# A change to a kernel

A Trainium2 kernel in raw Bass. Each change is traced through the code before it is run; then its result is given, and at the end why.

## The inputs

From the reference program:

~~~python
kernel_name = 'mk_adaln_ffn_d1_seqx_r2_033c92'
~~~

The reference program's inputs, by name, type and shape:

~~~text
x: float32 [32, 128, 2048]
condB_codebook: float32 [32]
L0_cond_weight: float32 [2048, 2048]
L0_cond_scale_log: float32 [2048, 16, 1]
L0_cond_lora_A: float32 [64, 2048]
L0_cond_lora_B: float32 [2048, 64]
L0_ffn_W_base: float32 [2048, 2048]
L0_ffn_b_base: float32 [2048]
L0_ffn_A_w: float32 [16, 2048]
L0_ffn_B_w: float32 [2048, 16]
L0_ffn_router_w: float32 [8, 2048]
L0_ffn_cores: float32 [8, 16, 16]
~~~

## The kernel

This version passes the check below. Parts that the changes do not touch are left out, as marked.

~~~python
import numpy as np
from contextlib import ExitStack
import concourse.bass as bass
import concourse.mybir as mybir
F32 = mybir.dt.float32
F32R = mybir.dt.float32r
I32 = mybir.dt.int32
U8 = mybir.dt.uint8
ALU = mybir.AluOpType
ACT = mybir.ActivationFunctionType
AXX = mybir.AxisListType.X
D = 2048
H = D // 2
NB = 16
NQ = 2 * NB
NT = 32
NE = 8
NR = 16
XW = NE + NR
DX = D + XW
NC = 32
NJ = NC - 1
NP = 7
NV = NJ - NP
NA, MK = NP - 1, NV - 1
SPARE_AT = (0, 3, 6, 10, 13, 16, 19)
FIRST_AT, EARLY_AT = (1, 3, 5, 8, 11, 14, 17), (0, 1, 3, 6, 10, 13, 16)
NORM_AT, SPLIT_EVERY = 8, 6
GROUP = (4, 4, 4, 4)
FINAL_ROW = NB * GROUP[0] - NB // 2
CUT = (0, 384, 768, 1152, 1664, DX)
NCH = 5
GROW = float(2.0 ** 100)
FULL = 255.0
NG = len(GROUP)
FIRST = tuple(sum(GROUP[:g]) for g in range(NG + 1))
GC_BEFORE = tuple(NCH * sum(n - 1 for n in GROUP[1:max(g, 1)]) for g in range(NG))
LAST = NG - 1
N0 = GROUP[0]
NMAX = max(GROUP)
NF, FINAL_WHOLE, FINAL_LEVELS = 5, 2, (2, 5, 6)
UNTIL_TOKENS, UNTIL_WEIGHTS = (16, 24, 32), (0, 18.5, 26.5, 32)
RAW = 2 * NMAX + 3
HIGH = 2 * NMAX
NM = 5
NS = NB * NCH
RING = 6
AHEAD = 3
ACT_CHUNKS, DVE_CHUNKS = (0, 1, 2), (3, 4)
PER_SLOT = tuple(len(range(p, NT, 3)) for p in range(3))
# ... lines 51 to 57 stand in the diff
NDELTA = 16 * len(QUAD)
NARROW, NDS = 4, 3
UNITS = NDELTA + NARROW
BOOK_LAG, BOOK_TWICE = 5, 15
PAIRS = NT // 2
HX = DX // 2
# ... lines 64 to 70 stand in the diff
         (7, 0), (2, 2), (2, 1), (2, 0), (4, 2), (4, 1), (4, 0))
NPR = len(ORDER)
OPERANDS_AT = (1, 2, 3, 4, 5)
AMONG_FORMED = {(2 * NCH - 1, 1): 0, (2 * NCH - 1, 2): 1}
LOW_AT, PAIR_AT = (40, 43, 56, 59), (104, 121)
SECOND = (506, 4)
SW = 680
SPLIT_SW, REST = 340, HX - SW
CHAIN_AT = (512 - SPLIT_SW, 3 * 512 - SPLIT_SW)
MIX = (("prod", 1), ("prod", 2), ("rest", 0, 0), ("prod", 6), ("prod", 5), ("rest", 0, 1), ("prod", 7), ("prod", 3),
       ("rest", 1, 0), ("prod", 4), ("rest", 1, 1))
MIX_START = (("prod", 1), ("prod", 2), ("rest", 0, 0), ("rest", 0, 1), ("prod", 6), ("prod", 5), ("rest", 1, 0), ("prod", 7),
             ("prod", 3), ("rest", 1, 1), ("prod", 4))
MIX_END = (("prod", 1), ("rest", 0, 0), ("prod", 5), ("prod", 6), ("rest", 0, 1), ("prod", 3), ("prod", 7), ("rest", 1, 0),
           ("prod", 2), ("prod", 4), ("rest", 1, 1))
MIXED = (1, 2)
MIX_FIRST, MIX_LAST = 1, PAIRS - 1
MIX_OF = {p: MIX_START if p == MIX_FIRST else MIX_END if p == MIX_LAST else MIX for p in range(MIX_FIRST, MIX_LAST + 1)}
NMIX = MIX_LAST - MIX_FIRST + 1
SUM_SLOT = {4: 0, 6: 1, 5: 2, 3: 3}
SPREAD_AT, SPREAD_HIGH_AT = ((0, 0), (0, 2), (1, 0)), ((0, 1), (0, 3), (0, 4), (1, 1))
SPREAD_LOW, SPREAD_LOW_AT = (0, 1, 2, 3), ((0, 5), (0, 6), (1, 1), (1, 2))
HIGH_SPLIT_AT = {1: {3: (16, 20), 7: (18, 22, 17), 9: (19, 21, 23)}, 2: {3: (24,), 7: (26, 25, 27)}}
LOW_SPLIT_AT = {1: {4: (16, 20), 7: (18, 22)}, 2: {4: (24,), 7: (26,), 9: (25,), 10: (27,)}}
LOW_SPLIT_LATER = {2: (17, 19, 21, 23), 3: ()}
SPARE_RAW = {1: (3, 4, 2), 2: (0, 1, 10)}
SPLITS = {1: tuple(range(8, 16)), 2: (16, 20, 18, 22, 17, 19, 21, 23), 3: (24, 26, 25, 27, 28, 29, 30, 31)}
SPLIT_POS = {q: 8 * (g - 1) + k for g, qs in SPLITS.items() for k, q in enumerate(qs)}
VECTOR_SPLITS = (17, 19, 21, 23, 25, 27, 28, 29, 30, 31)
IN_PIECES = (*range(20, 24), *range(28, 32))
LATE_HALF = {1: 19, 2: 27}
NOT_AHEAD = (24, *LATE_HALF.values())
WAIT_LEVELS, END_LEVELS, WAIT_SLOTS = 14, 9, 4
LATE_SPLITS = {26: 28, 30: 29, 46: 30, 62: 31}
COMPUTE = (
    "es", "bk", "lbh", "lbl", "lah", "lal", "pd", "dl", "wg", "n", "mk", "mp", "ac", "tm", "pp", "cl", "ws", "we", "wh", "wl",
    "row", "fs", "fa", "vh", "vl", "rh", "rl", "g0", "hi", "lo", "used", "gc", "gh", "gl", "xh", "xl", "mc", "ea", "ed",
    "bw0", "bshi", "bs", "cr0", "s1", "s0",     "mx", "nm", "ex", "sm", "rc", "pr", "z", "pz", "zt", "pm", "mh", "ml",
    "br", "bh", "bl", "qs", "qh", "ql",
    "wd", "oh", "ol", "xe", "tt", "th", "tl", "ys", "yh", "yl", "ps", "rd", "lw", "lr",
)
LOADS = (
    "sl", "lb0", "lb1", "lb2", "la0", "cb", "id", "la", "ds0", "ds1", "ds2", "dq0", "dq1", *(f"w{r}" for r in range(RAW)), "r0", "r1", "r2", "f2", "f3", "f5", "f6", "f7",
    *(f"k{r}" for r in range(RING)), "x0", "x1", "x2", "x3", "pi0", "pi1", "pi2", "po0", "po1", "po2",
    *(f"pj{k}" for k in range(5)), *(f"ou{k}" for k in range(5)), "xs0", "xs1", "bw", "bb", "cr",
)
def group_of(b):
    return next(g for g in range(NG) if FIRST[g] <= b < FIRST[g + 1])
def startup():
    for q in range(2 * N0):
        for j in range(NV):
            yield ("unit", q, j)
            if j == 7 and q:
                yield ("rows", q - 1)
            if j == 3 and q >= 3 and q % 2:
                yield ("rows_out", (q - 3) // 2)
        yield ("effect", q)
    yield ("unit", 2 * N0, 0)
    yield ("final_split",)
    for k in range(NB // 2):
        if k in FINAL_LEVELS:
            yield ("unit", 2 * N0, 1 + FINAL_LEVELS.index(k))
        yield ("final", k)
        if k == 4:
            yield ("x_split", 0, 0)
    yield ("rows_out", N0 - 1)
    yield ("x_split", 0, 1)
class Background:
    def __init__(self):
        self.q, self.j, self.split = 2 * N0, 1 + len(FINAL_LEVELS), 2 * N0
    def level(self, consumed):
        yield ("unit", self.q, self.j)
        if self.j % SPLIT_EVERY == SPLIT_EVERY - 1 and (self.q, self.j) > LAST_DELTA and self.split < 2 * FIRST[2]:
            yield from self.splits(min(self.q, self.split + 1), consumed)
        self.j += 1
        if self.j == NV:
            yield ("effect", self.q)
            self.q, self.j = self.q + 1, 0
    def splits(self, until, consumed):
        while self.split < until and self.split - HIGH < consumed:
# ... lines 151 to 158 left out
def weights_of(g, back):
    until = UNTIL_WEIGHTS[g]
    back.begin(until)
    if g == LAST:
        yield from last_weights()
        return
    for s in range(NS):
# ... lines 166 to 170 left out
        if s == NS - 10:
            yield ("x_split", g, 0)
            yield ("x_split", g, 1)
        wait = WAIT_SLOTS if g - 1 in MIXED else 0
        yield from back.levels(until, min(1.0, max(0, s + 1 - wait) / (NS - 6 - wait)), 2 * FIRST[g])
# ... lines 176 to 186 left out
def mixed_tokens_of(g, back):
# ... lines 188 to 192 left out
    for k, u in enumerate(UNITS_OF[g]):
        p, at = u[0], k - PAIR_FIRST[g][u[0]]
# ... lines 195 to 197 left out
        if (p, at) in SPREAD_AT:
# ... lines 199 to 201 left out
        if (p, at) in SPREAD_HIGH_AT:
            yield ("spread_high", g, SPREAD_HIGH_AT.index((p, at)))
        if (p, at) in SPREAD_LOW_AT:
# ... lines 205 to 244 left out
def last_weights():
    for s in range(NSL):
        yield ("slot", LAST, s)
# ... lines 248 to 255 left out
        if s in LOW_AT:
            yield ("low_weights", LOW_AT.index(s))
# ... lines 258 to 263 left out
    for k in range(NB):
        yield from operand_steps(NSL // NB - 1, k)
# ... lines 266 to 269 left out
        after = {4: (("peak", a),), 5: (("pair_high", p + 1), ("pair_sums", p + 1)), 6: (("weigh", a), ("peak", b)),
                 8: (("weigh", b),), 9: (("turn", a),), 11: (("mix", a),), 12: (("sharpen", a),),
                 13: (("sums_high", p + 1), ("pair_low", p + 1)), 14: (("turn", b),), 15: (("mix", b), ("second", p, 0)),
                 16: (("sharpen", b),), 17: (("second", p, 1), ("first_done", p)),
                 18: (("second", p, 2),), 19: (("second", p, 3),)}
# ... lines 275 to 280 left out
def walk():
    yield from startup()
    back = Background()
    for g in range(NG):
# ... lines 285 to 288 left out
        elif g < LAST:
            yield from tokens_of(g, back)
    yield from last_tokens()
class Room:
    def __init__(self, nc, ctx):
        self.nc = nc
        self.top = -(-nc.sbuf_base // 32) * 32
        at_op = self.space(288)
        raw = [self.space(H * 4) for _ in range(RAW)]
        self.wr = [self.put(f"wr{r}", at, H) for r, at in enumerate(raw)]
        self.wl = [self.put(f"wl{r}", at, H, F32R) for r, at in enumerate(raw)]
        self.wh = [self.take(f"wh{r}", H, F32R) for r in range(HIGH)]
        at_wh = self.top - HIGH * H * 4
        self.lbh = self.put("lbh", at_wh, D, F32R)
        self.lb = self.put("lb", at_wh + 8192, D)
        self.lbl = self.put("lbl", at_wh + 8192, D, F32R)
        self.ds = [self.put(f"ds{k}", at_wh + 16384 + 4096 * k, H) for k in range(NDS)]
        self.la = self.put("la", at_wh + 28672, 640)
        at_g = [self.top + k * 4 * DX for k in (N0 - 1, NMAX + N0 - 1)]
        at_first = self.top
        self.gah, self.gal = self.take("gh", NMAX * DX, F32R), self.take("gl", NMAX * DX, F32R)
        self.gh, self.gl = ([t[:, DX * k:DX * (k + 1)] for k in range(NMAX)] for t in (self.gah, self.gal))
        at_x = [self.space(NMAX * 512) for _ in range(3)]
        self.xw = [self.put(f"xw{p}", at, NMAX * 128) for p, at in enumerate(at_x)]
        self.xl = [self.put(f"xl{p}", at, NMAX * 128, F32R) for p, at in enumerate(at_x)]
        at_v = self.top + NMAX * 512
        self.xh = [self.take(f"xh{p}", NMAX * 128, F32R) for p in range(3)]
        self.vh = self.put("vh", at_v, H, F32R)
        at_p = [self.space(DX * 4) for _ in range(3)]
        self.part = [self.put(f"part{p}", at, DX) for p, at in enumerate(at_p)]
        self.rows = [self.put(f"rows{p}", at, DX) for p, at in enumerate(at_p)]
        self.rl = [self.put(f"rl{p}", at, DX, F32R) for p, at in enumerate(at_p)]
        rings = [(FINAL_ROW + k) % 3 for k in range(3)]
        self.fr = [self.rows[p] for p in rings]
        self.fl = [self.rl[p] for p in rings]
        self.fr[2:2] = [self.put(f"fr{k}", at, DX) for k, at in enumerate(at_g)]
        self.fl[2:2] = [self.gh[N0 - 1], self.gl[N0 - 1]]
        self.rh = [self.put(f"rh{k}", raw[0] + 4 * DX * k, DX, F32R) for k in range(3)]
        at_k = [at_p[HOME[r]] + (r % 2) * 4096 for r in range(RING)]
        self.kw = [self.put(f"kw{r}", at, 512) for r, at in enumerate(at_k)]
        self.kl = [self.put(f"kl{r}", at, 512, F32R) for r, at in enumerate(at_k)]
        self.kh = [self.put(f"kh{r}", at + 2048, 512, F32R) for r, at in enumerate(at_k)]
        at_dl = self.top
        self.dl = [self.take(f"dl{k}", H) for k in range(2)]
        at_pp = self.top
        self.pp = self.take("pp", H)
        self.tm = [self.take("tm0", H), self.put("tm1", at_v, H)]
        self.mk = [self.take(f"mk{k}", H, U8) for k in range(NM)]
        self.mp = [self.take(f"mp{k}", H, U8) for k in range(2)]
        at_las = self.top
        self.las = self.take("las", 1024, F32R)
        self.sc = self.take("sc", NB * NB)
        self.rs = self.take("rs", NB * NB)
        self.idn = self.take("idn", 128)
        self.cb = self.take("cb", NC)
        self.cn = self.take("cn", NC)
        self.u = self.take("u", NC + 1)
        self.th = self.take("th", NJ)
        self.bj = self.take("bj", NJ)
        self.dj = self.take("dj", NJ)
        self.d0 = self.take("d0", 1)
        self.sm = self.take("sm", 2)
        assert self.top <= nc.sbuf_usable_end
        self.tmp = self.put("tmp", at_x[0], 1536)
        assert 48 * SW <= HIGH * H * 4
        flat = [[grouped(self.put(f"{name}{k}", at_wh + 8 * SW * (3 * place + k), 2 * SW, dtype), 2) for k in range(3)]
                for name, place, dtype in (("tr", 0, F32), ("th", 0, F32R), ("tf", 1, F32), ("tl", 1, F32R))]
        self.sum_raw, self.sum_h, self.sum_f, self.sum_l = flat
        fourth = [both_blocks(t, 0, 1) for t in (self.put("gf", at_first + 4 * NMAX * DX, NMAX * DX), self.gah, self.gal)]
        for places, at in zip(flat, (0, 1, 0, 2)):
            places.append(fourth[at])
        self.sf = self.put("sf", at_las, 1024)
        self.fourth, self.sh, self.sl = {}, {}, {}
        for g, (x, h, l) in SPARE_RAW.items():
            self.fourth[g] = (self.put(f"xw3{g}", raw[x], 512), self.put(f"xl3{g}", raw[x], 512, F32R),
                              self.put(f"xh3{g}", raw[x] + 2048, 512, F32R))
            self.sh[g] = self.put(f"sh{g}", raw[h], 1024, F32R)
            self.sl[g] = self.put(f"sl{g}", raw[l], 1024, F32R)
        at = raw[SPARE_RAW[1][1]]
        self.sums_guest = (self.put("sw", at, 512), self.put("swl", at, 512, F32R), self.put("swh", at + 2048, 512, F32R))
        row, r0 = 4 * DX, raw[0]
        ops = [[at_first + k * row for k in range(7)],
               [at_first + 7 * row, at_dl, at_op, at_op + row, at_op + 2 * row, r0 + 44864, r0 + 44864 + row]]
        both = [[self.put(f"op{kp}{k}", ops[kp][k], DX, F32R) for k in range(7)] for kp in range(2)]
        self.oh = [[t[:, 0:HX] for t in ts] for ts in both]
        self.ol = [[t[:, HX:DX] for t in ts] for ts in both]
# ... lines 375 to 381 stand in the diff
        self.pxl = [self.put(f"pxl{k}", at, 1024, F32R) for k, (at, _, _) in enumerate(at_sets)]
        self.pxh = [self.put(f"pxh{k}", at, 1792, F32R) for k, (_, at, _) in enumerate(at_sets)]
        self.ps = [self.put(f"ps{k}", at, 1024) for k, (_, _, at) in enumerate(at_sets)]
        self.psl = [self.put(f"psl{k}", at, 1024, F32R) for k, (_, _, at) in enumerate(at_sets)]
        self.xe = self.put("xe", at_bs + 4 * D + 4096, 416)
        self.bw = self.put("bw", r0, D)
        self.bs = self.put("bs", at_bs, D, F32R, 96)
        self.sa = [self.put(f"sa{k}", at_las + 512 * k, 128, F32R, 96) for k in range(3)]
        self.z = [self.put("z0", at_las + 1536, 128), self.rs[:, 0:128]]
        self.zt = self.put("zt", at_las + 2048, 128)
        self.cr = self.put("cr", at_las + 2560, 96)
        self.ex = self.put("ex", at_las + 2944, NE)
        self.pe = self.put("pe", at_las + 2976, NE)
        self.st = self.put("st", at_las + 3008, 4)
        def bank(name, n=1):
            return ctx.enter_context(nc.psum_tensor(name, [128, n * 512], F32))[:]
        self.acc = bank("acc", 2)
        self.pd = bank("pd")
        self.mm = bank("m", NCH)
        self.m = [self.mm[:, 512 * c:512 * (c + 1)] for c in range(NCH)]
        self.pz, self.pm, self.second = self.acc[:, 0:128], self.acc[:, 128:256], (self.acc[:, 512:1024], self.acc[:, 0:512])
        self.chain_a, self.chain_b = (self.m[2], self.m[1], self.pd), (self.m[4], self.m[3], self.m[0])
    def token(self, g, t):
        k = x_buffer(g, t)
        return self.fourth[g] if k == 3 else (self.xw[k], self.xl[k], self.xh[k])
    def ring(self, g, s):
        kind = GUEST[g].get(s)
        if kind is None:
            return self.kw[s % RING], self.kl[s % RING], self.kh[s % RING]
        if kind == "sums":
            return self.sums_guest
        n = int(kind[1])
        return self.guest[n] if kind[0] == "g" else (self.xw[n], self.xl[n], self.xh[n])
    def put(self, name, at, n, dtype=F32, rows=128):
        return self.nc.alloc_sbuf_tensor_at(name, [rows, n], dtype, offset=at)[:]
    def space(self, size):
        at = self.top
        self.top += -(-size // 32) * 32
        return at
    def take(self, name, n, dtype=F32):
        return self.put(name, self.space(n * (1 if dtype is U8 else 4)), n, dtype)
def grouped(t, a):
    return t.rearrange("p (a i) -> p a i", a=a)
def quarter(t, i, j):
    return t[:, 512 * i:512 * (i + 1)].rearrange("p (a j i) -> p a j i", a=2, j=2)[:, :, j, :]
def per_group(t, g0, n):
    return t[:, g0:g0 + n].unsqueeze(2).to_broadcast([128, n, 128])
def width(c):
    return CUT[c + 1] - CUT[c]
def cols(c):
    return slice(CUT[c], CUT[c + 1])
def slot_width(g, s):
    if g < LAST:
        return width(s // NB)
    a, z = SEG[s % NS // NB]
    return 2 * (z - a)
def slots_of(g):
    return NSL if g == LAST else NS
def halves(t):
    return t.rearrange("p (h i) -> p h i", h=2)
def read_before(i):
    same = [j for j in range(NPR) if ORDER[j][1] == ORDER[i][1] and (ORDER[j][0] in (2, 3, 5)) == (ORDER[i][0] in (2, 3, 5))]
    return same[same.index(i) - 1] - (NPR if i == same[0] else 0)
def added_before(i):
    same = [j for j in range(i) if ORDER[j][1] == ORDER[i][1] and TARGET[ORDER[j][0]] == TARGET[ORDER[i][0]]]
    return same[-1] if same else None
def pair_part(t):
    return (t + 1) % 5
def second_cols(u):
    return slice(HX + SECOND[0] * (u % 2), HX + SECOND[0] * (u % 2 + 1))
def k_landed(g, s):
    return 16 * ((g - 1) * PER_RING[s % RING] + s // RING + 1)
def slot_round(g, t):
    return 16 * (g * PER_SLOT[t % 3] + t // 3 + 1)
def first_at_home(g, s):
    return s not in GUEST[g] and all(k in GUEST[g] for k in range(s % RING, s, RING))
def wait_consumed(e, S, q):
    g = group_of(q // 2)
    if q // 2 == N0 - 1:
        e.wait_ge(S["g0"], N0 - 1 + NCH)
    elif g == 0:
        e.wait_ge(S["row"], NB * (q // 2 + 1))
    else:
        e.wait_ge(S["used"], NS * g)
# ... lines 466 to 498 left out
PAIR_FIRST = {g: {p: min(k for k, u in enumerate(UNITS_OF[g]) if u[0] == p) for p in range(PAIRS)} for g in MIXED}
# ... lines 500 to 503 left out
def last_unit(g, t, reads):
    return max(k for k, u in enumerate(UNITS_OF[g]) if u[0] == t // 2 and t % 2 in unit_tokens(u)[reads])
def first_unit(g, t, reads):
    return min(k for k, u in enumerate(UNITS_OF[g]) if u[0] == t // 2 and t % 2 in unit_tokens(u)[reads])
def prod_unit(g, p, n):
    return PAIR_FIRST[g][p] + MIX_OF[p].index(("prod", n))
def half_done_at(p):
    if not mixed(p):
        return NCH
    return 1 + max(k for k, u in enumerate(MIX_OF[p]) if unit_tokens((p, *u))[0] == (0,))
def bank_last(g, v):
    return max(k for k, u in enumerate(UNITS_OF[g]) if v in unit_banks(u))
# ... lines 516 to 547 left out
    elif c in ACT_CHUNKS:
# ... lines 549 to 551 left out
def delta_places():
    late = [(0, j) for j in range(6, 22, 2)] + [(1, j) for j in range(1, 7)] + [(2, 3), (2, 4)]
    late += [(q, j) for q in range(3, 2 * N0) for j in range(3, 7)]
    late += [(q, j) for q in range(2 * N0, NQ) for j in range(5, NV, 3)]
# ... lines 556 to 571 left out
def raw_of(q):
    return q % RAW
# ... lines 574 to 577 left out
def scale_steps(e, R, S):
# ... lines 579 to 595 left out
    for n, c in enumerate(EXP[2:-1]):
# ... lines 597 to 604 left out
    for n, k in enumerate((k1, k2)):
# ... lines 606 to 615 left out
def book_steps(e, R, S):
    cb, cn, th, dj, sm, u = R.cb, R.cn, R.th, R.dj, R.sm, R.u
    bk = S["bk"]
    e.wait_ge(S["cb"], 16)
    yield e.tensor_scalar(cn, cb, -1.0, None, ALU.mult).then_inc(bk, 1)
    e.wait_ge(bk, 1)
    yield e.tensor_tensor(cn, cn, cb, ALU.max).then_inc(bk, 1)
    e.wait_ge(bk, 2)
    yield e.tensor_reduce(sm[:, 0:1], cn, AXX, ALU.max).then_inc(bk, 1)
    e.wait_ge(bk, 3)
    yield e.tensor_scalar(sm[:, 0:1], sm[:, 0:1], 1e-8, None, ALU.max).then_inc(bk, 1)
    e.wait_ge(bk, 4)
    yield e.reciprocal(sm[:, 1:2], sm[:, 0:1]).then_inc(bk, 1)
    e.wait_ge(bk, 5)
    yield e.tensor_scalar(cn, cb, sm[:, 1:2], None, ALU.mult).then_inc(bk, 1)
    e.wait_ge(bk, 6)
    yield e.tensor_tensor(th, cn[:, 0:NJ], cn[:, 1:NC], ALU.add).then_inc(bk, 1)
    e.wait_ge(bk, 7)
    yield e.tensor_scalar(th, th, 0.5, None, ALU.mult).then_inc(bk, 1)
    yield e.tensor_tensor(R.d0, cn[:, 1:2], cn[:, 0:1], ALU.subtract).then_inc(bk, 1)
    yield e.tensor_tensor(dj, cn[:, 1:NC], cn[:, 0:NJ], ALU.subtract).then_inc(bk, 1)
    e.wait_ge(bk, 10)
    yield e.tensor_scalar(dj, dj, 1.0 / FULL, None, ALU.mult).then_inc(bk, 1)
    yield e.memset(u[:, 0:1], -3e38).then_inc(bk, 1)
    yield e.memset(u[:, NC:NC + 1], 3e38).then_inc(bk, 1)
    for n, g in enumerate((16, 8, 4, 2, 1)):
        m = NC // (2 * g)
        e0, e1 = g, g + 2 * g * (m - 1) + 1
        e.wait_ge(bk, 13 + 2 * n)
        yield e.tensor_tensor(u[:, e0:e1:2 * g], th[:, e0 - 1:e1 - 1:2 * g], u[:, e0 - g:e1 - g:2 * g],
                              ALU.max).then_inc(bk, 1)
        e.wait_ge(bk, 14 + 2 * n)
        yield e.tensor_tensor(u[:, e0:e1:2 * g], u[:, e0:e1:2 * g], u[:, e0 + g:e1 + g:2 * g],
                              ALU.min).then_inc(bk, 1)
    e.wait_ge(bk, 23)
    yield e.tensor_scalar(R.bj, u[:, 1:NC], -GROW, None, ALU.mult).then_inc(bk, 1)
BOOK_READY = 24
def sync_program(e, R, S, io, part, delta, out):
    def raw(q):
        b, h = q // 2, q % 2
        if q >= RAW:
            wait_consumed(e, S, q - RAW)
        if q == 2 * FIRST[LAST]:
            e.wait_ge(S["mc"], sums_free(1))
        if q == 2 * FIRST[LAST] + 2:
            e.wait_ge(S["used"], NS + 6)
        e.dma_start(R.wr[raw_of(q)], io["w"][b][:, h * H:(h + 1) * H]).then_inc(S[f"w{raw_of(q)}"], 16)
    def lora(Q):
        first, n = QUAD[Q]
        e.wait_ge(S["lal"], Q)
        if Q == 1:
            e.wait_ge(S["pd"], NARROW)
        e.dma_start(R.la[:, 0:128 * n], io["la"][:, 128 * first:128 * (first + n)]).then_inc(S["la"], 16)
    def delta_out(n):
        ot, p = n % 16, n // 2 % NDS
        first, many = QUAD[n // 16]
        e.wait_ge(S["dl"], unit_at(n) + 1)
        e.dma_start(delta[first:first + many, :, (ot - 1) * 128:(ot + 1) * 128].rearrange("b p i -> p b i"),
                    R.ds[p][:, 0:256 * many].rearrange("p (b i) -> p b i", b=many)).then_inc(S[f"ds{p}"], 16)
    def delta_in(q):
        b, h = q // 2, q % 2
        pairs = 8 * ((b - 1) // 4) + 4 * h + 4
        for p in range(NDS):
            e.wait_ge(S[f"ds{p}"], 16 * len(range(p, pairs, NDS)))
        e.wait_ge(S["we"], q - 1)
        e.dma_start(R.dl[q % 2], delta[b, :, h * H:(h + 1) * H]).then_inc(S[f"dq{q % 2}"], 16)
    def row(r):
        if r >= 3:
            e.wait_ge(S["row"], r - 2)
        at = r % NB if r < FINAL_ROW + 2 else FINAL_ROW % NB + 4
        e.dma_start(R.rows[r % 3], io["wb"][at]).then_inc(S[f"r{r % 3}"], 16)
    def final_row(k):
        if k >= NF:
            e.wait_ge(S["row"], FINAL_ROW + k - NF + 1)
        e.dma_start(R.fr[k % NF], io["wb"][FINAL_ROW % NB + k]).then_inc(S[f"f{k}"], 16)
    def weight(g, s):
        r, c, t, w = s % RING, s // NB, s % NB, slot_width(g, s)
        if s >= RING:
            e.wait_ge(S["used"], NS * (g - 1) + s - RING + 1)
        guest = GUEST[g].get(s)
        if (g, s) == (LAST, 2):
            e.wait_ge(S["mc"], sums_free(2))
        elif (g, s) == (LAST, 3):
# ... lines 699 to 704 stand in the diff
            p = HOME[r]
            e.wait_ge(S[f"po{p}"], 16 * (g * PER_SLOT[p] + (g == LAST and p == (NT - 1) % 3) * (len(LAST_STORES) - 1)))
        if g == LAST:
            first = 2 * (HX - SEG[c % NCH][1])
            e.dma_start(R.ring(g, s)[0][:, 0:w], io["ws"][t][:, first:first + w]).then_inc(S[f"k{r}"], 16)
        else:
            e.dma_start(R.ring(g, s)[0][:, 0:w], io["wb"][t][:, cols(c)]).then_inc(S[f"k{r}"], 16)
    def load_x(g, t):
        k = x_buffer(g, t)
        if g == 0 and t >= 3:
            e.wait_ge(S["mc"], NCH * (t - 2))
        elif g and t >= 4:
            e.wait_ge(S["mc"], multiplied(g, last_unit(g, t - 4, 1)))
        elif g:
            e.wait_ge(S["mc"], MC_BASE[g])
            if k == 3:
                e.wait_ge(S["used"], NS * g)
        a, n = FIRST[g] * 128, GROUP[g] * 128
        e.dma_start(R.token(g, t)[0][:, 0:n], io["x"][t][:, a:a + n]).then_inc(S[f"x{k}"], 16)
    def load_part(g, t):
        if t < 3:
            e.wait_ge(S["used"], NS * (g - 1) + RELEASED[t])
        else:
            e.wait_ge(S[f"po{t % 3}"], slot_round(g, t - 3))
        e.dma_start(R.part[t % 3], part[t]).then_inc(S[f"pi{t % 3}"], 16)
    def store_part(g, t):
        if g == 0:
            for c in range(NCH):
                wait_evacuated(e, S, g, t, c)
        else:
            e.wait_ge(S["ed"], added(g, last_unit(g, t, 0)))
        e.dma_start(part[t], R.part[t % 3]).then_inc(S[f"po{t % 3}"], 16)
    def store_piece(t, c0, c1):
        e.wait_ge(S["ed"], added(LAST - 1, last_unit(LAST - 1, t, 0)))
        e.dma_start(part[t][:, c0:c1], R.part[t % 3][:, c0:c1]).then_inc(S[f"po{t % 3}"], 16)
    def small_factors(n):
        if n == 0:
            e.wait_ge(S["bw0"], 1)
        if n < 3:
            e.dma_start(R.bw[32 * n:32 * n + NR, :], io["bw"]).then_inc(S["bw"], 16)
        elif n < 5:
            k = 64 * (n - 3) + NR
            e.dma_start(R.bw[k:k + 1, :], io["b"]).then_inc(S["bb"], 16)
        else:
            k = 32 * (n - 5)
            if n == 5:
                e.wait_ge(S["cr0"], 1)
            e.dma_start(R.cr[:, k:k + NR], io["cores"]).then_inc(S["cr"], 16)
    def load_pair(p):
        if p == 0:
            e.wait_ge(S["mc"], MC_BASE[LAST])
        elif p == 1:
            e.wait_ge(S["used"], NS * (LAST - 1) + NSL)
        else:
            e.wait_ge(S["ps"], NPR * (p - 1))
        a, n = FIRST[LAST] * 128, 512
        for k in range(2):
            e.dma_start(R.px[p % 2][:, n * k:n * (k + 1)], io["x"][2 * p + k][:, a:a + n]).then_inc(S[f"xs{p % 2}"], 16)
    def load_last(t):
        k = pair_part(t)
        if t < 5:
            e.wait_ge(S["used"], NS * (LAST - 1) + RELEASED_LAST[t])
        else:
            e.wait_ge(S[f"ou{k}"], 16 * (t // 5))
        e.dma_start(R.pq[k], part[t]).then_inc(S[f"pj{k}"], 16)
    def store_first(p):
        t, last = 2 * p, max(i for i in range(NPR) if TARGET[ORDER[i][0]][0] == 0)
        e.wait_ge(S["rd"], NPR * p + last + 1)
        e.wait_ge(S["lr"], 4 * p + 2)
        e.dma_start(out[t], R.pq[pair_part(t)][:, 0:D]).then_inc(S[f"ou{pair_part(t)}"], 16)
    def store_second(p):
        t = 2 * p + 1
        e.wait_ge(S["rd"], NPR * (p + 1))
        e.wait_ge(S["lr"], 4 * p + 4)
        e.dma_start(out[t], R.pq[pair_part(t)][:, 0:D]).then_inc(S[f"ou{pair_part(t)}"], 16)
    def store_last():
        t, k = NT - 1, pair_part(NT - 1)
        e.wait_ge(S["lr"], 4 * PAIRS)
        e.dma_start(out[t][:, HX:D], R.pq[k][:, HX:D]).then_inc(S[f"ou{k}"], 16)
        e.wait_ge(S["rd"], NPR * PAIRS - 1)
        e.dma_start(out[t][:, TRI[1]:HX], R.pq[k][:, TRI[1]:HX]).then_inc(S[f"ou{k}"], 16)
        e.wait_ge(S["rd"], NPR * PAIRS)
        e.dma_start(out[t][:, 0:TRI[1]], R.pq[k][:, 0:TRI[1]]).then_inc(S[f"ou{k}"], 16)
    e.dma_start(R.sc, io["sl"]).then_inc(S["sl"], 16)
    e.dma_start(R.cb, io["cb"].partition_broadcast(128)).then_inc(S["cb"], 16)
    e.dma_start(R.la[0:64, 0:128], io["la"][0:64, 0:128]).then_inc(S["la0"], 16)
    e.dma_start(R.lb[0:64, 0:H], io["lb"][0:64, 0:H]).then_inc(S["lb0"], 16)
    raw(0)
    e.dma_start(R.lb[0:64, H:D], io["lb"][0:64, H:D]).then_inc(S["lb1"], 16)
    e.dma_start(R.lb[64:128, :], io["lb"][64:128, :]).then_inc(S["lb2"], 16)
    e.dma_start(R.la[:, 128:640], io["la"][:, 128:640]).then_inc(S["la"], 16)
    raw(1)
    e.dma_start(R.idn, io["id"]).then_inc(S["id"], 16)
    for q in range(2, 2 * N0 + 1):
        raw(q)
    for r in range(3):
        row(r)
    for ev in walk():
        what, at = ev[0], ev[1:]
        if what == "unit":
            q, j = at
            if j == 0 and 2 * N0 < q + 1 < NQ and q + 1 not in NOT_AHEAD:
                raw(q + 1)
            if at in DELTA_AT:
                n = DELTA_AT[at]
                if n % 2:
                    delta_out(n)
                if n % 16 == 3 and n // 16 + 1 < len(QUAD):
                    lora(n // 16 + 1)
            if j == 5 and 1 <= q < NQ - 1:
                delta_in(q + 1)
            if at == (1, 12):
                e.wait_ge(S["es"], SCALE_READY)
                load_x(0, 0)
                load_x(0, 1)
        elif what == "rows":
            for r in range(8 * at[0] + 3, 8 * at[0] + 11):
                row(r)
            if at[0] == 2 * N0 - 3:
                final_row(2)
                final_row(3)
        elif what == "final" and at[0] + NF < NB // 2:
            final_row(at[0] + NF)
        elif what == "slot":
            g, s = at
            if s + RING < slots_of(g):
                weight(g, s + RING)
            if g == LAST:
                if s in LAST_STORES:
# ... lines 834 to 843 stand in the diff
                load_x(g, 1)
            if s == NS - 5:
                load_part(g, 0)
            if s == NS - 3:
                load_part(g, 1)
            if s == NS - 1:
                load_part(g, 2)
        elif what == "chunk":
            g, t, c = at
            if c == 0:
                if t + 2 < NT:
                    load_x(g, t + 2)
                if t:
                    store_part(g, t - 1)
            if t == NT - 1 and c == 1:
                for s in range(RING):
                    weight(g + 1, s)
        elif what == "late_half":
            raw(LATE_HALF[at[0]])
        elif what == "fetch":
            g, p = at
            if p == 0:
                load_x(g, 2)
            if p + 1 < PAIRS:
                load_x(g, 2 * p + 3)
            if p:
                load_part(g, 2 * p + 1)
                store_part(g, 2 * p - 1)
        elif what == "fetch_ahead":
            load_x(*at)
        elif what == "more":
            g, p = at
            if p:
                load_part(g, 2 * p + 2)
        elif what == "half_done":
            g, p = at
            store_part(g, 2 * p)
            if p == PAIRS - 1 and g == 1:
                raw(2 * FIRST[LAST])
        elif what == "next_weights":
            for s in range(RING):
                weight(at[0] + 1, s)
        elif what == "close":
            if at[0] + 1 < LAST:
                store_part(at[0], NT - 1)
        elif what == "small_factors":
            small_factors(*at)
        elif what == "pair":
            p = at[0]
            if p + 1 < PAIRS:
                load_pair(p + 1)
                load_last(2 * p + 2)
                load_last(2 * p + 3)
        elif what == "first_done":
            store_first(*at)
        elif what == "second_done":
            if at[0] + 1 < PAIRS:
                store_second(*at)
    store_last()
    for k in range(5):
        e.wait_ge(S[f"ou{k}"], 16 * (len([t for t in range(NT) if pair_part(t) == k]) + 2 * (pair_part(NT - 1) == k)))
def tensor_program(e, R, S):
    def narrow(n):
        h, r = n // 2, n % 2
        if n == 0:
            e.wait_ge(S["la0"], 16)
        e.wait_ge(S[f"lb{h}"], 16)
        if n >= 2:
            e.wait_ge(S["dl"], n - 1)
        for k in range(4):
            ot = slice(h * H + (4 * r + k) * 128, h * H + (4 * r + k + 1) * 128)
            done = e.matmul((R.pd, R.m[NCH - 1])[n % 2][:, k * 128:(k + 1) * 128], R.lb[0:64, ot], R.la[0:64, 0:128],
                            start=True, stop=True)
        done.then_inc(S["pd"], 1)
    def wide(n):
        at, ot = unit_at(n), slice(n % 16 * 128, (n % 16 + 1) * 128)
        first, last = lora_columns(n // 16)
        w = last - first
        if n in (0, 8):
            e.wait_ge(S["lbl"], n // 8 + 1)
# ... lines 924 to 933 left out
    def rows(q):
# ... lines 935 to 938 left out
        for t in range(8 * h, 8 * h + 8):
            r = NB * b + t
            e.wait_ge(S[f"r{r % 3}"], 16 * (r // 3 + 1))
            for c in range(NCH):
                if t == 0 and b:
                    e.wait_ge(S["lo"], NCH * (b - 1) + c + 1)
                done = e.matmul(R.m[c][:, 0:width(c)], R.wr[raw_of(q)][:, (t % 8) * 128:(t % 8 + 1) * 128],
                                R.rows[r % 3][:, cols(c)], start=t == 0, stop=t == NB - 1 and not own(b, c))
            done.then_inc(S["row"], 1)
        if h:
            if b == 0:
                e.wait_ge(S["id"], 16)
            one(R.m[next(c for c in range(NCH) if own(b, c))], b,
                next(c for c in range(NCH) if own(b, c))).then_inc(S["g0"], 1)
    def final(k):
        b = N0 - 1
        at, kh = slice(k * 128, (k + 1) * 128), R.rh[k % 3]
        for c in range(NCH):
            bank = R.m[c][:, 0:width(c)]
            if k < FINAL_WHOLE:
# ... lines 959 to 961 left out
                done = e.matmul(bank, R.wr[raw_of(2 * N0 - 1)][:, at], R.fr[k][:, cols(c)], start=False, stop=False)
# ... lines 963 to 972 left out
            done = e.matmul(bank, R.wl[raw_of(2 * N0 - 1)][:, at], kh[:, cols(c)], start=False,
                            stop=k == NB // 2 - 1 and not own(b, c))
            if k == NB // 2 - 1:
                if own(b, c):
                    done = one(bank, b, c)
                done.then_inc(S["g0"], 1)
        if k < NB // 2 - 1:
            done.then_inc(S["row"], 1)
    def slot(g, s):
# ... lines 982 to 986 left out
        e.wait_ge(S["gl"], NS * (g - 1) + s + 1)
        h, w = t // 8, width(c)
        for i in range(n):
# ... lines 990 to 998 left out
            high, low = R.wh[high_of(q)][:, at], R.wl[raw_of(q)][:, at]
# ... lines 1000 to 1005 left out
            if i == n - 1:
                done.then_inc(S["used"], 1)
            elif t == NB - 1:
                done.then_inc(S["gc"], 1)
    def last_slot(s):
        kp, at, t = s // NS, s // NB, s % NB
# ... lines 1012 to 1017 left out
        if s == NS:
            e.wait_ge(S["wd"], 10)
        e.wait_ge(S["gl"], NS * (LAST - 1) + s + 1)
        for i in range(2):
            b, v = FIRST[LAST] + 2 * kp + i, 2 * at + i
            q, o = 2 * b + h, b * 128 - HX
            bank = R.m[v % NCH]
            if t == 0:
                if v < NCH:
                    wait_evacuated(e, S, LAST - 1, NT - 1, v)
# ... lines 1028 to 1030 left out
            high, low = R.wh[high_of(q)][:, r], R.wl[raw_of(q)][:, r]
            kl, kh = (k[:, 0:2 * w] for k in R.ring(LAST, s)[1:])
# ... lines 1033 to 1039 left out
        done.then_inc(S["used"], 1)
# ... lines 1041 to 1069 left out
        at = 256 * (int(name[1]) - 1) + 128 * kp
# ... lines 1071 to 1086 left out
        before = bank_before(g, k)
# ... lines 1088 to 1119 left out
        at = {"A11": 256 * kp, "A12": 256 * kp + 128, "A22": 512 + 128 * kp}.get(name)
# ... lines 1121 to 1131 left out
    def prod(p, i):
# ... lines 1133 to 1155 left out
        if n in (2, 4):
            t = 2 * p + (n == 4)
            if r == 2:
                e.wait_ge(S["ml"], t + 1)
                if p == 0:
                    e.wait_ge(S["bs"], 4)
            done = e.matmul(bank, R.sa[t % 3], R.bs[:, c0:c1], start=False, stop=True, skip_group_check=n == 4)
        done.then_inc(S["ps"], 1)
    def second(p, u):
# ... lines 1165 to 1167 left out
        elif n == 0:
            e.wait_ge(S["cl"], NQ)
        if u % 2:
            e.wait_ge(S["ml"], 2 * p + 2)
        e.matmul(R.second[u % 2][:, 0:SECOND[0]], R.sa[t % 3], R.bs[:, second_cols(u)], start=True, stop=True).then_inc(S["lw"], 1)
# ... lines 1173 to 1179 left out
    def turn(t):
# ... lines 1181 to 1183 left out
        else:
            e.wait_ge(S["cl"], NQ)
# ... lines 1186 to 1197 left out
    for ev in walk():
        what, at = ev[0], ev[1:]
# ... lines 1200 to 1206 left out
        elif what == "slot":
            if at[0] == LAST:
# ... lines 1209 to 1223 left out
def scalar_program(e, R, S):
    def lora_b(h):
        e.wait_ge(S[f"lb{h}"], 16)
        e.wait_ge(S["lb2"], 16)
        e.activation(R.lbh[:, h * H:(h + 1) * H], R.lb[:, h * H:(h + 1) * H], ACT.Copy).then_inc(S["lbh"], 1)
# ... lines 1229 to 1239 left out
        at, p, ot, many = unit_at(n), n // 2 % NDS, n % 2 * 128, QUAD[n // 16][1]
# ... lines 1241 to 1246 left out
    def unit(q, j):
        m, w = MK * q + j - 1, R.wr[raw_of(q)]
# ... lines 1249 to 1262 left out
    def split(q):
# ... lines 1264 to 1272 left out
        e.activation(R.wh[high_of(q)], R.wr[raw_of(q)], ACT.Copy).then_inc(S["wh"], 1)
    def final_weights():
        at = slice(FINAL_WHOLE * 128, H)
        e.wait_ge(S["we"], 2 * N0)
        e.activation(R.vh[:, at], R.wr[raw_of(2 * N0 - 1)][:, at], ACT.Copy).then_inc(S["vh"], 1)
# ... lines 1278 to 1282 left out
    def weight(g, s):
        r, w = s % RING, slot_width(g, s)
# ... lines 1285 to 1287 left out
    def rows_out(b):
        for c in range(NCH):
            e.wait_ge(S["g0"], b + 1 + (c if b == N0 - 1 else 0))
            e.activation(R.gh[b][:, cols(c)], R.m[c][:, 0:width(c)], ACT.Copy).then_inc(S["hi"], 1)
    def chunk_out(g, c):
        n = GROUP[g]
        for i in range(n):
# ... lines 1295 to 1297 left out
            else:
                e.wait_ge(S["used"], NS * (g - 1) + NB * (c + 1))
# ... lines 1300 to 1308 left out
    def token_sums_high(g, p):
# ... lines 1310 to 1312 left out
        elif g > 1:
            e.wait_ge(S["used"], NS * g)
# ... lines 1315 to 1320 left out
    def low_weights(k):
        at = slice(512 * k, 512 * (k + 1))
        if k == 0:
            e.wait_ge(S["bw"], 48)
            e.wait_ge(S["bb"], 32)
            e.wait_ge(S["cl"], NQ)
            e.wait_ge(S["pp"], NA * NQ)
        e.activation(R.bs[:, at], R.bw[0:96, at], ACT.Copy).then_inc(S["bshi"], 1)
    def copied(n, i):
        kp, (a, z) = n // NCH, SEG[n % NCH]
        w, x, y = z - a, R.m[2 * n % NCH], R.m[(2 * n + 1) % NCH]
        if i == 0:
            e.wait_ge(S["used"], NS * (LAST - 1) + NB * (n + 1))
# ... lines 1334 to 1376 left out
        what, at = ev[0], ev[1:]
# ... lines 1378 to 1396 left out
        elif what in ("split", "split_high"):
# ... lines 1398 to 1436 left out
def vector_program(e, R, S):
# ... lines 1438 to 1468 left out
    def unit(q, j):
        w, m = R.wr[raw_of(q)], MK * q + j - 1
# ... lines 1471 to 1488 left out
    def final_weights():
        q = 2 * N0 - 1
        w, d = R.wr[raw_of(q)], R.dl[q % 2]
        a, z = slice(0, 512), slice(512, H)
# ... lines 1493 to 1500 left out
    def final_low():
        q, at = 2 * N0 - 1, slice(FINAL_WHOLE * 128, H)
        w, v = R.wr[raw_of(q)], R.wl[raw_of(q)]
# ... lines 1504 to 1538 left out
    def split(q):
        e.wait_ge(S["wh"], SPLIT_POS[q] + 1)
        e.tensor_tensor(R.wl[raw_of(q)], R.wr[raw_of(q)], R.wh[high_of(q)].bitcast(F32), ALU.subtract).then_inc(S["wd"], 1)
    def spread(g, k):
# ... lines 1543 to 1546 left out
        if k == 0:
            e.wait_ge(S["used"], NS * g)
# ... lines 1549 to 1568 left out
    def weight(g, s):
        w = slot_width(g, s)
        e.wait_ge(S["gh"], NS * (g - 1) + s + 1)
# ... lines 1572 to 1599 left out
        which, h = TARGET[n]
# ... lines 1601 to 1605 left out
        before = added_before(i)
        if before is not None:
            e.wait_ge(S["rd"], NPR * p + before + 1)
        at = R.pq[k][:, c0:c1]
# ... lines 1610 to 1612 left out
        at = R.pq[pair_part(t)][:, second_cols(u)]
# ... lines 1614 to 1644 left out
    for ev in walk():
        what, at = ev[0], ev[1:]
# ... lines 1647 to 1696 left out
        elif what in ("split", "split_low"):
            if at[0] in VECTOR_SPLITS:
                split(*at)
        elif what == "cleared":
            wait_consumed(e, S, RAW * (NQ // RAW) + 1)
            e.wait_ge(S["mc"], MC_BASE[LAST])
# ... lines 1703 to 1709 left out
        elif what == "low_weights":
            c = slice(512 * at[0], 512 * (at[0] + 1))
            e.wait_ge(S["bshi"], at[0] + 1)
            e.tensor_tensor(R.bs[64:96, c], R.bw[64:96, c], R.bs[64:96, c].bitcast(F32), ALU.subtract).then_inc(S["bs"], 1)
# ... lines 1714 to 1728 left out
def gpsimd_program(e, R, S):
    def normalise(q):
        w, d = R.wr[raw_of(q)], R.dl[q % 2]
        e.wait_ge(S[f"w{raw_of(q)}"], 16 * (q // RAW + 1))
# ... lines 1733 to 1739 left out
    def divided(q):
        w = R.wr[raw_of(q)]
# ... lines 1742 to 1755 left out
        elif i in (2, 3):
# ... lines 1757 to 1775 left out
    def effective(q):
        w = R.wr[raw_of(q)]
# ... lines 1778 to 1781 left out
    def corrected(q):
        w = R.wr[raw_of(q)]
        e.wait_ge(S["ws"], q + 1)
        e.tensor_tensor(w, w, R.dl[q % 2], ALU.add).then_inc(S["we"], 1)
    def split(q):
        e.wait_ge(S["wh"], SPLIT_POS[q] + 1)
        e.tensor_tensor(R.wl[raw_of(q)], R.wr[raw_of(q)], R.wh[high_of(q)].bitcast(F32),
# ... lines 1789 to 1795 left out
    def token_sums(g, p):
# ... lines 1797 to 1803 left out
        if p == MIX_FIRST:
            e.wait_ge(S["used"], NS * g)
# ... lines 1806 to 1814 left out
    def operands(n):
        kp, (c0, c1) = n // NCH, SEG[n % NCH]
        for i, k in enumerate((4, 6, 5, 3)):
# ... lines 1818 to 1842 left out
    def clear():
        e.wait_ge(S["pd"], UNITS)
        e.wait_ge(S["ql"], sums_count(LAST - 1, MIX_LAST))
# ... lines 1846 to 1851 left out
    def lora_b(h):
        at = slice(h * H, (h + 1) * H)
# ... lines 1854 to 1858 left out
    for ev in walk():
        what, at = ev[0], ev[1:]
        if what == "unit":
# ... lines 1862 to 1881 left out
            if j == NORM_AT and q + 1 < NQ and q + 1 not in NOT_AHEAD:
# ... lines 1883 to 1897 left out
        elif what in ("split", "split_low"):
            if at[0] not in VECTOR_SPLITS:
                split(*at)
        elif what == "slot":
            if at == (LAST, 20):
# ... lines 1903 to 1911 left out
        elif what == "close":
            if at[0] == 1:
                normalise(2 * FIRST[LAST])
# ... lines 1915 to 1925 left out
        S = {name: ctx.enter_context(nc.semaphore(f"s_{name}")) for name in COMPUTE}
# ... lines 1927 to 1972 left out
~~~

## The check

Each version is built for the chip and then run in the instruction-level simulator with its race detector on. The run must end, and the outputs must be finite and agree with the reference within bounds. A version can fail by a data race, a semaphore race, a deadlock, NaN or inf, wrong values, a read of memory that it has not written, or a refusal by the build. The simulator fills memory that was never written with NaN and refuses most reads of bytes that still belong to an earlier tile. The race detector takes semaphore waits and drains, with what follows from them, as order. Queue order serves between TensorE's matmuls and transposes, except in the row-tile case below; on another engine it does not order a compute instruction's write after an earlier compute instruction's read, whatever the distance. It also counts as data races, when nothing orders them, two engines on one PSUM bank and 32-partition quadrant, reads included; two matmuls from different row tiles of one tiling mode into one bank and quadrant; and two Pool instructions in which different Q7 cores both read or both write the same 16 partitions, the cores being counted from each operand's start partition. A wait on an engine's compute instruction covers its earlier compute instructions. Most reads of SBUF or PSUM bytes last written under another tensor's name are refused, padding included.

## Change 1, to the kernel above

~~~diff
--- before.py
+++ after.py
@@ -51,7 +51,7 @@
 PER_RING = tuple(len(range(r, NS, RING)) for r in range(RING))
 HOME = (2, 2, 0, 0, 1, 1)
 GUEST = {1: {4: "x2", 5: "x0"}, 2: {2: "x0", 3: "x1", 4: "x2", 5: "sums"},
-         3: {2: "g0", 3: "g1", 4: "x2", 5: "x0", 10: "g0", 11: "g1", 16: "x2", 17: "x0"}}
+         3: {2: "g0", 3: "g1", 4: "x2", 5: "x0", 10: "g0", 11: "g1", 16: "x2", 17: "x0", 156: "g2", 157: "g3"}}
 LAST_STORES = {5: (0, 518), 7: (518, 1036), 9: (1036, 1554), 11: (1554, DX)}
 RELEASED = (NS - 4, NS - 2, NS)
 QUAD = ((1, 4), (5, 4), (9, 4), (13, 3))
@@ -64,7 +64,7 @@
 SEG = ((832, HX), (624, 832), (416, 624), (208, 416), (0, 208))
 TRI = (0, 346, 692, HX)
 NSL = 2 * NS
-RELEASED_LAST = (NSL - 4, NSL - 2, NSL, NSL, NSL)
+RELEASED_LAST = (NSL - 4, NSL - 8, NSL, NSL, NSL)
 FACTOR = {1: ("A11", 0), 2: ("A12", 1), 3: ("S4", 2), 4: ("A22", 3), 5: ("S1", 4), 6: ("S2", 5), 7: ("S3", 6)}
 TARGET = {1: (0, 0), 2: (0, 0), 3: (0, 1), 4: (1, 0), 5: (1, 1), 6: (0, 1), 7: (1, 1)}
 ORDER = ((1, 2), (5, 2), (1, 1), (6, 2), (3, 2), (1, 0), (7, 2), (5, 1), (6, 1), (5, 0), (6, 0), (3, 1), (7, 1), (3, 0),
@@ -375,7 +375,7 @@
         self.pq = [*self.part, self.put("part3", r0 + 24576, DX), self.put("part4", r0 + 24576 + row, DX)]
         self.tt = self.put("tt", r0 + 24576 + 2 * row, 4 * 208)
         self.guest = [(self.put(f"gw{k}", at, 416), self.put(f"gwl{k}", at, 416, F32R), self.put(f"gwh{k}", at + 1664, 416, F32R))
-                      for k, at in enumerate((r0 + 10 * 4 * H, at_dl))]
+                      for k, at in enumerate((r0 + 10 * 4 * H, at_dl, r0, r0 + 4096))]
         at_bs = at_dl + row
         at_sets = ((at_x[0], at_x[0] + 4096, at_bs + 4 * D), (r0 + 61440, r0 + 65536, r0 + 72704))
         self.px = [self.put(f"px{k}", at, 1024) for k, (at, _, _) in enumerate(at_sets)]
@@ -699,6 +699,8 @@
             e.wait_ge(S["we"], NQ)
         elif guest == "sums":
             e.wait_ge(S["mc"], sums_free(1))
+        elif guest == "g2":
+            e.wait_ge(S["bs"], len(LOW_AT))
         elif guest is not None and s < RING:
             e.wait_ge(S["mc"], x_released(g - 1, int(guest[1])))
         elif guest is None and (s < RING or first_at_home(g, s)):
@@ -834,10 +836,10 @@
                     store_piece(NT - 1, *LAST_STORES[s])
                 if s == PAIR_AT[0] - 10:
                     load_pair(0)
+                if s == NSL - RING - 1:
+                    load_last(1)
                 if s == NSL - 5:
                     load_last(0)
-                if s == NSL - 3:
-                    load_last(1)
                 continue
             if s == NS - 20:
                 load_x(g, 0)
~~~

### Trace

1. Hunks, in order:
   - `GUEST[3]` gains 156: "g2" and 157: "g3".
   - `RELEASED_LAST[1]` falls from NSL-2 to NSL-8, the `used` wait in `load_last(1)`.
   - `self.guest` gains places r0 and r0 + 4096, with names gw2/gwl2/gwh2 and gw3/gwl3/gwh3.
   - `weight` gains a wait on `bs` >= `len(LOW_AT)` for "g2".
   - `load_last(1)` moves from event s == NSL-3 = 157 to s == NSL-RING-1 = 153.

2. Ring arithmetic. NS = 80, NSL = 160, RING = 6. Slots 156 and 157 have r = 0 and 1, whose home is part 2 by `HOME = (2, 2, 0, 0, 1, 1)`. `pair_part(1)` is 2, so `load_last(1)` fills part 2. Home users of r = 0, 1 now end at slots 150 and 151, and 152 consumed slots is NSL-8. The new constant is exact.

   `load_last(0)` goes to part 1. Its r = 4, 5 end at slots 154 and 155, so NSL-4 still holds. Part 2's earlier reuse is therefore closed by `e.wait_ge(S["used"], NS * (LAST - 1) + RELEASED_LAST[t])`.

3. Can the sync queue block itself? At event 150, `weight(LAST, 156)` waits for `used` >= 160+156-6+1 = 311, meaning slots 0..150 are done. At event 153, after `weight(LAST, 159)` waits for 314, `load_last(1)` waits for 312. That is already met, so no cycle arises. The `bs` wait needs four increments, made at slots 40, 43, 56 and 59 by `low_weights`. They precede event 150, so it ends.

4. Width. Slot 156 has s % 80 // 16 = 4 and `SEG[4] = (0, 208)`, so w = 416, exactly the guest tensors' width. In `ring`, `int(kind[1])` gives 2 and 3, and the list now has four entries. g2 covers r0+0..3328; g3 covers r0+4096..7424.

5. Who else holds those bytes? `self.bw = self.put("bw", r0, D)` covers r0..r0+8192. The vector subtraction increments `bs` after waiting for `bshi`, so `bs` >= 4 covers both the scalar and vector reads of bw printed. That overlap closes. Slot 157 has no `bs` wait of its own, but it is issued later on the same sync queue, after that wait was met.

   Group-3 raw weights q = 24..31 sit in q % 11 = 2..9, so raw 0 and 1 hold none of them. part3 begins at r0+24576, clear of both places.

6. The strip below raw is next: `at_op = self.space(288)` is taken immediately before raw, so r0 = at_op + 288. The operand table is `ops[1] = [at_first + 7 * row, at_dl, at_op, at_op + row, ...]`, with row = 4*2072 = 8288. So op12 (kp = 1, k = 2) covers r0-288..r0+8000, enclosing both new guests.

   `oh[1][2]` column c lies at r0-288+4c, so g2 covers its columns 72..904. `ol[1][2]` starts 4144 bytes later, at r0+3856, so g3 covers its columns 60..892.

7. Is op12 already filled when slot 156 loads? `copied(n, i)` splits kp = 1 into n = 5..9 and waits `NB * (n + 1)`: segment 5 (columns 832..1036) is ready after 96 slots, 6 (624..832) after 112, 7 (416..624) after 128, 8 (208..416) after 144, and 9 (0..208) after 160. The operand is thus gathered segment by segment in slots 96..160.

   Slot 144 starts banks v = 18, 19, reusing those of v = 13, 14, so segments 6 and 7 must have left PSUM before it. By the DMA at 311 consumed slots, segments 5 to 7 belong to op12. The bodies that fill index 2 are left out, but `FACTOR[3] = ("S4", 2)` shows that index used by a product.

8. Consequence. The DMA into gw2 and the splits into gwl2/gwh2 overwrite finished columns 416..904 of the high half; gw3 does the same to the low half. Only segment 9, columns 0..208, is formed after slot 160, so nothing printed rewrites the others. The `bs` wait guards only bw. A later product reading op12 then meets bytes last written under gwl2, gwh2, gwl3 or gwh3, which the check refuses.

9. Is there also a race? Segment 8's op12 writes become ready after slot 144 and are not implied by `used` >= 311 through bank reuse. They may be unordered with the DMA into g2. The step order around events 145 to 150 is left out, so that race is possible, not certain.

10. Weighing. The ring release, widths, bw and waits hold. Placing g2 and g3 inside op12 destroys operands on every schedule, and the product then reads foreign bytes. A race over segment 8 is the rival first report. The forecast is a refused read of bytes owned by another tensor.

Verdict before the run: it reads memory that it has not written, or goes out of bounds (chance of passing: 4 in 100).

### Result

The version failed with a data race.

~~~text
RaceCondition: Single-core race (core 0)
WRITE(gw2_205) without proper synchronization with prior op READ(op12_191) which is DVE instruction #1789, but this WRITE is only synchronized with DVE instructions through #1784. The current op is SDMA packets on HWDGE queue of SP (qSPDynamicHW) engines 0,1,2,3,4,5,6,7,8,9,10,11,12,13,14,15 (#754 on engine 0).
Prior Instruction I-10722 : DVE TensorTensor wait:S[s_oh]>=27 out=[dt.float32r@op12_191_set+1244:[[2072, 128], [1, 208]]] in=[dt.float32@m_set+1232:[[2560, 128], [1, 208]], dt.float32@op12_191_set+208:[[2072, 128], [1, 208]]] op=AluOpType.subtract  update:S[s_ol]++1
Current Instruction I-1946 :  SP DMACopy wait:S[s_bs]>=4 out=[dt.float32@gw2_205_set:[[416, 128], [1, 416]]] in=[dt.float32@in_ws_set+3184248:[[2072, 128], [1, 416]]] queue=qSPDynamicHW mode=Copy oob_is_err=True cce_op=AluOpType.bypass single_packet=False ant_dge_precooked=True  update:S[d_k0]+=16
~~~

## Trying a fix

Step 9 suspected a race over segment 8, on the layout of step 6: gw2_205 is loaded after S[s_bs]>=4, and no wait orders that load after DVE #1789's read of op12_191 from column 208; the load follows DVE only through #1784. Guests need bytes outside op12, such as raw 6 and 8, idle once slot 151 is consumed.

~~~diff
--- before.py
+++ after.py
@@ -376,5 +376,5 @@
         self.tt = self.put("tt", r0 + 24576 + 2 * row, 4 * 208)
         self.guest = [(self.put(f"gw{k}", at, 416), self.put(f"gwl{k}", at, 416, F32R), self.put(f"gwh{k}", at + 1664, 416, F32R))
-                      for k, at in enumerate((r0 + 10 * 4 * H, at_dl, r0, r0 + 4096))]
+                      for k, at in enumerate((r0 + 10 * 4 * H, at_dl, raw[6], raw[8]))]
         at_bs = at_dl + row
         at_sets = ((at_x[0], at_x[0] + 4096, at_bs + 4 * D), (r0 + 61440, r0 + 65536, r0 + 72704))
@@ -701,5 +701,5 @@
             e.wait_ge(S["mc"], sums_free(1))
         elif guest == "g2":
-            e.wait_ge(S["bs"], len(LOW_AT))
+            e.wait_ge(S["used"], NS * (LAST - 1) + NSL - NB // 2)
         elif guest is not None and s < RING:
             e.wait_ge(S["mc"], x_released(g - 1, int(guest[1])))
~~~

Raw 6 and 8 held q = 28 and 30, the first halves of blocks 14 and 15, last read at slot 151 if t // 8 picks the half, as is likely. `used` >= 312 covers that, and slot 151 needs no later load, so no deadlock. Each guest needs 3328 of 4096 bytes. part3 and part4 are refilled only after 320, when both guests are consumed. A left-out use of those bytes is the remaining risk. Chance of passing: 87 in 100.

The patched version passed the check.

The pass confirms that the moved places with `used` >= 312 leave no fault that the check reports; the patched version was not run on a chip. The patch cures the fault. That `t // 8` picks the half in `last_slot` was a reading of left-out lines, and the pass agrees with it. It gives up one slot of lead: slot 156's load waits for slot 151, not 150. The `bs` wait went with the overlap on `bw`.

## Why change 1 failed

The deciding rule is the check's: semaphore waits and drains, with what follows from them, are the order that counts here. Before the change no ring load wrote inside this operand, so the later `used` counts had nothing of it to protect.

The results on a chip would be at risk too: the Trainium skill, on its page "Trainium Architecture — The Big Picture", calls unsynchronized concurrent access to the same memory a real hazard, and the load overwrites finished operand columns anyway.

The trace in hindsight. Steps 6 and 7 found the overlap and the segment times correctly. Step 9 then named segment 8 against this load, but called the race "possible, not certain", which is fair while the step order is left out. The false step is 10, which forecast the refused read as the first report and the race only as its rival. The detector asks whether waits order the pair: had the subtraction stood earlier in its queue than the instruction that raised `gl` for slot 150, it would have been ordered.

The printed code pointed to the race without settling it: 311 covers slot 150, and v = 18, 19 reuse only the banks of v = 13, 14, leaving banks 1 and 2, which hold segment 8, without a later user in these slots. Step 7 also went too far on segment 7: its v = 15 lies in bank 0, which v = 18, 19 do not reuse either, so that bank count alone does not show the segment gone from PSUM. The load also comes before any product's read of the damaged columns, so the race is met earlier.

Step 9 considered segment 8's writes; the message names a read by the low-half subtraction. Step 5 is right that `bs` closes `bw`.

Step 8's second fault, a product reading bytes last written under the guests' names, was not reached by the failing run. The patched version lacks it, since places 6 and 8 lie outside op12.

To carry over. When a load is given bytes inside a buffer that is still being filled piece by piece, check for each piece whether the load's waits imply its last reader and writer; a missing order is a race, here met at the load, before any later read of the damaged data.
